# A change to a kernel

A Trainium2 kernel in raw Bass. Each change is traced through the code before it is run; then its result is given, and at the end why.

## The inputs

From the reference program:

~~~python
kernel_name = 'mk_dlrm_tower_d1_rec_r8_758a94'
~~~

The reference program's inputs, by name, type and shape:

~~~text
dense_ctx: float32 [2048, 16]
ids: int32 [2048, 40]
tbl_0: float32 [1000, 64]
tbl_1: float32 [1250, 64]
tbl_2: float32 [1000, 64]
tbl_3: float32 [12500, 64]
tbl_4: float32 [12500, 64]
tbl_5: float32 [1000, 64]
tbl_6: float32 [1000, 64]
tbl_7: float32 [1000, 64]
tbl_8: float32 [12500, 64]
tbl_9: float32 [12500, 64]
tbl_10: float32 [1000, 64]
tbl_11: float32 [125000, 64]
tbl_12: float32 [1250, 64]
tbl_13: float32 [125000, 64]
tbl_14: float32 [1000, 64]
tbl_15: float32 [1250, 64]
tbl_16: float32 [1250, 64]
tbl_17: float32 [1250, 64]
tbl_18: float32 [125000, 64]
tbl_19: float32 [12500, 64]
tbl_20: float32 [1000, 64]
tbl_21: float32 [12500, 64]
tbl_22: float32 [1250, 64]
tbl_23: float32 [1000, 64]
tbl_24: float32 [1000, 64]
tbl_25: float32 [12500, 64]
tbl_26: float32 [1000, 64]
tbl_27: float32 [1000, 64]
tbl_28: float32 [1000, 64]
tbl_29: float32 [12500, 64]
tbl_30: float32 [1000, 64]
tbl_31: float32 [1000, 64]
tbl_32: float32 [1000, 64]
tbl_33: float32 [1000, 64]
tbl_34: float32 [1000, 64]
tbl_35: float32 [1000, 64]
tbl_36: float32 [1000, 64]
tbl_37: float32 [1250, 64]
tbl_38: float32 [1250, 64]
tbl_39: float32 [1000, 64]
W_top1: float32 [796, 512]
b_top1: float32 [512]
W_top2: float32 [512, 256]
b_top2: float32 [256]
W_top3: float32 [256, 1]
L0_rec_W: float32 [780, 64, 64]
~~~

## The kernel

This version passes the check below. Parts that the changes do not touch are left out, as marked.

~~~python
from contextlib import ExitStack
import concourse.bass as bass
import numpy as np
from concourse import mybir
ALU = mybir.AluOpType
ACT = mybir.ActivationFunctionType
AX = mybir.AxisListType
F32 = mybir.dt.float32
I32 = mybir.dt.int32
P = 128
FIELDS, DIM = 40, 64
DUOS = FIELDS // 2
QUADS = DUOS // 4
BLOCK = 512
SUBS = BLOCK // P
NB = 4
H1, H2 = 512, 256
M1, M2 = H1 // P, H2 // P
MOVED = [0, 4, 4, 8, 8]
FOLD = 2 * 8
GROUP = 4
HALF = GROUP // 2
X_SLOTS = 24
ROW_SLOTS = 12
WF_SLOTS, WR_SLOTS = 4, 2
U_SLOTS = 3
FPROD_SLOTS = 9
Z_SPARE = 2
RPROD_SLOTS = {'V': 2, 'A': 3, 'P': 2}
HOT = 4
HOT_PARTS = 125
HOT_LOADS = [slice(0, 112), slice(112, 125)]
HOT_FIELDS = [2 * (DUOS - 1 - n) + par for n in range(HOT) for par in range(2)]
TABLE_ROWS = {32: 1000, 33: 1000, 34: 1000, 35: 1000, 36: 1000, 37: 1250, 38: 1250, 39: 1000}
HOT_SPLIT = [TABLE_ROWS[f] // HOT_PARTS for f in HOT_FIELDS]
HOT_AT = [DIM * sum(HOT_SPLIT[:i]) for i in range(len(HOT_SPLIT) + 1)]
HOT_STEPS = [(2 * n + par, c) for n in range(HOT) for c in range(max(HOT_SPLIT[2 * n:2 * n + 2]))
             for par in range(2) if c < HOT_SPLIT[2 * n + par]]
HOT_END = [max(i for i, (h, _) in enumerate(HOT_STEPS) if h // 2 == n) + 1 for n in range(HOT)]
HOT_SLOTS = 14
def standing_units():
    out = []
    for n in range(DUOS):
        if n % 2:
            out.append(("D", n, n - 1))
        out += [("F", n, k) for k in range(MOVED[n // 4], n)]
    return out
STANDING = standing_units()
CHUNKS_R = [(q, k) for q in range(QUADS) for k in range(MOVED[q])]
MOVING = [("R", c, s) for c in range(len(CHUNKS_R)) for s in range(SUBS)]
NF, NR = len(STANDING), len(MOVING)
NC = len(CHUNKS_R)
GROUPS = NF // GROUP
NT = 2 * NF
Z_TILES = 64
K_GROUPS = Z_TILES // (2 * GROUP)
ZF = -(-NT // Z_TILES)
Z_LAST = NT - Z_TILES * (ZF - 1)
R_PAIRS = NC * FOLD
ZR = -(-R_PAIRS // P)
ZK = ZF + ZR
ZB_SLOTS = ZR + 2
DENSE = 16
DENSE_CHUNK, DENSE_ROW = (ZF - 1, 96) if Z_LAST <= 48 else (ZK - 1, R_PAIRS % P)
assert Z_LAST <= 48 or 0 < DENSE_ROW <= P - DENSE
def z_rows(k):
    if k == DENSE_CHUNK:
        return DENSE_ROW + DENSE
    return P if k < ZF else min(P, R_PAIRS - P * (k - ZF))
def z_strips(k):
    return 3 if k == ZF - 1 == DENSE_CHUNK else 4
W1_COLS, W2_COLS = ZK * H1, M1 * H2
assert NF % GROUP == 0 and Z_TILES % (2 * GROUP) == 0
def pair_index(i, j):
    return i * (2 * FIELDS - i - 1) // 2 + j - i - 1
def z_place(t):
    k, r = divmod(t, Z_TILES)
    strips = z_strips(k)
    return k, r % strips, 2 * (r // strips)
def tile_pairs(f, half):
    kind, n, k = STANDING[f]
    if kind == "D":
        m = DUOS - 1 - (n - 1 if half == 0 else n)
        pair = (2 * m, 2 * m + 1)
        return (None, pair) if half == 0 else (pair, None)
    i, j = 2 * (DUOS - 1 - n) + half, 2 * (DUOS - 1 - k)
    return (i, j), (i, j + 1)
def moving_pair(c, half, e):
    q, k = CHUNKS_R[c]
    return 2 * (DUOS - 1 - 4 * q - e // 2) + e % 2, 2 * (DUOS - 1 - k) + half
def lay_standing(w):
    out = np.zeros((NF // HALF, P, HALF, P), np.float32)
    for f, (kind, _, _) in enumerate(STANDING):
        for half in range(2):
            for par, pair in enumerate(tile_pairs(f, half)):
                if pair is not None:
                    one = w[pair_index(*pair)]
                    out[f // HALF, half * DIM:(half + 1) * DIM, f % HALF, par * DIM:(par + 1) * DIM] = (
                        one.T if kind == "D" and half == 1 else one)
    return out.reshape(NF // HALF, P, HALF * P)
def lay_moving(w):
    out = np.zeros((NC, P, 8, DIM), np.float32)
    for c in range(NC):
        for half in range(2):
            for e in range(8):
                out[c, half * DIM:(half + 1) * DIM, e] = w[pair_index(*moving_pair(c, half, e))].T
    return out.reshape(NC, P, 8 * DIM)
def lay_mlp(w1, b1, w2, b2, w3):
    lay1 = np.zeros((P, ZK, H1), np.float32)
    for t in range(NT):
        k, strip, r = z_place(t)
        for par, pair in enumerate(tile_pairs(t // 2, t % 2)):
            if pair is not None:
                lay1[32 * strip + r + par, k] = w1[pair_index(*pair)]
    for c in range(NC):
        for a in range(FOLD):
            row = FOLD * c + a
            lay1[row % P, ZF + row // P] = w1[pair_index(*moving_pair(c, a // 8, a % 8))]
    n_pairs = FIELDS * (FIELDS - 1) // 2
    lay1[DENSE_ROW:DENSE_ROW + DENSE, DENSE_CHUNK] = w1[n_pairs:]
    lay2 = w2.reshape(M1, P, H2).transpose(1, 0, 2)
    return np.concatenate([lay1.reshape(P, -1), lay2.reshape(P, -1), b1.reshape(M1, P).T, b2.reshape(M2, P).T,
                           w3.reshape(M2, P).T], axis=1)
T_UNIT, T_SUMS, T_DUO, T_PASS, T_TURN = 0.846, 0.41 * GROUP, 0.44, 0.858, 0.17
T_PROD, T_VSUM, T_PART, T_COPY, T_RELU = 1.131, 1.127, 0.48, 0.58, 0.69
T_GATHER, T_ROWS, T_FOLD = 1.25, 2.5, 3.3
T_PACE, PACE_OVER, AHEAD_OF = 1.6, 4, 1.0
LAG_PE, LAG_DVE, LAG_ACT, LAG_POOL = 0.225, 0.15, 0.09, 0.08
T_FIRST = 4.3
T_HOT, T_BUILD, T_TABLE, T_TABLES = 0.423, 0.35, 5.5, 2.8
LEAD, LEAST, ROWS_LEAD = 4, 1, 5
STALL, GAP = 0.05, 0.2
MLP_GAP, MLP_PACE = 4, 14
AHEAD, BEHIND = 2, 6
A_MOST, P_MOST = 1.5, 1
def tail_of(b):
    return ([("zr", b, c) for c in range(ZR)] + [("l1", b, m) for m in range(M1)] +
            [("l2", b, m) for m in range(M2)] + [("l3", b, 0)])
class Plan:
    def __init__(self):
        self.order, self.pool, self.dve, self.act = [], [], [], []
        self.units, self.owner = [], {}
        self.pe_t, self.dve_t, self.act_t, self.pool_t = 0.0, 0.0, 0.0, T_FIRST
        self.prod_at, self.half_at, self.z_at = [], [], []
        self.rsum_at, self.copied, self.arrived, self.turned_at = {}, {}, {}, []
        self.bank_at = 0.0
        self.outstanding = {"A": [], "V": [], "P": []}
        self.queue = {e: [] for e in "VAP"}
        self.parts = []
        self.gathered, self.built = 2 * SUBS * HOT, 0
        self.gather_at, self.main_at, self.paced = [], [], 0
        self.need = 0
        self.f_units, self.r_units = [], []
        self.rows_of = {}
        self.mode = "main"
        self.steps_at, self.builds_at = [], []
        self.uses_f = {n: max(f for f, (_, m, k) in enumerate(STANDING) if n in (m, k)) for n in range(DUOS)}
        self.uses_r = {n: max([r for r, (_, c, _) in enumerate(MOVING) if CHUNKS_R[c][1] == n], default=-1)
                       for n in range(DUOS)}
        self.quad_r = {q: max([r for r, (_, c, _) in enumerate(MOVING) if CHUNKS_R[c][0] == q], default=-1)
                       for q in range(QUADS)}
    def rows_free(self, v):
        old = v - ROW_SLOTS
        if old < 0:
            return 0.0
        if old < HOT:
            return self.builds_at[-1] if len(self.builds_at) == len(HOT_STEPS) else None
        if old >= len(self.turned_at):
            return None
        b, n = divmod(old, DUOS)
        at = self.turned_at[old]
        r = self.quad_r[n // 4]
        if r >= 0:
            if NR * b + r >= len(self.r_units):
                return None
            at = max(at, self.prod_at[self.r_units[NR * b + r]])
        return at
    def run_pool(self, until):
        while self.pool_t < until:
            v, part = divmod(self.gathered, 2 * SUBS)
            free = self.rows_free(v) if v < DUOS * NB else None
            fold = self.queue["P"][0] if self.queue["P"] else None
            fold_at = max(self.pool_t, self.prod_at[fold]) if fold is not None else None
            hurry = v - self.need < ROWS_LEAD
            gather_at = None
            if free is not None:
                gather_at = max(self.pool_t, free)
                if len(self.gather_at) >= PACE_OVER:
                    gather_at = max(gather_at, self.gather_at[-PACE_OVER] + PACE_OVER * T_PACE)
            if gather_at is not None and (fold is None or gather_at <= fold_at and hurry or
                                          gather_at + T_GATHER < fold_at or gather_at <= fold_at):
                if gather_at >= until:
                    return
                after = 0 if v < DUOS else sum(at <= gather_at - AHEAD_OF for at in self.main_at)
                self.pool.append(("gather", v, part, after if after > self.paced else 0))
                self.paced = max(self.paced, after)
                self.gather_at.append(gather_at)
                self.pool_t = gather_at + (T_PACE if v < DUOS else T_GATHER)
                self.gathered += 1
                if part == 2 * SUBS - 1:
                    self.arrived[v] = self.pool_t + T_ROWS
            elif fold is not None:
                if fold_at >= until:
                    return
                self.fold()
            else:
                return
    def fold(self):
        u = self.queue["P"].pop(0)
        self.pool.append(("sum", u, 0, 0))
        self.pool_t = max(self.pool_t, self.prod_at[u]) + T_FOLD
        self.rsum_at[u] = self.pool_t + LAG_POOL
    def part(self):
        u, j = self.parts.pop(0)
        self.act.append(("part", u, j))
        self.act_t = max(self.act_t, self.prod_at[u]) + T_PART
        if j + 2 == FOLD:
            self.rsum_at[u] = self.act_t + LAG_ACT
    def run_act(self, until):
        while self.parts and max(self.act_t, self.prod_at[self.parts[0][0]]) < until:
            self.part()
    def do_act(self, what, ready, time):
        self.run_act(ready)
        self.act.append(what)
        self.act_t = max(self.act_t, ready) + time
        return self.act_t + LAG_ACT
    def vsum(self):
        u = self.queue["V"].pop(0)
        self.dve.append(("sum", u))
        self.dve_t = max(self.dve_t, self.prod_at[u] - LAG_DVE) + T_VSUM
        self.rsum_at[u] = self.dve_t + LAG_DVE
    def slot_free(self, e):
        mine = [u for u in self.r_units if self.owner[u] == e]
        if len(mine) < RPROD_SLOTS[e]:
            return 0.0
        u = mine[-RPROD_SLOTS[e]]
# ... lines 237 to 244 left out
    def take(self, u, ready):
        _, kind, n, _ = self.units[u]
        if kind == "R":
# ... lines 248 to 250 left out
            e = self.owner[u]
        while self.queue["V"] and max(self.dve_t, self.prod_at[self.queue["V"][0]] - LAG_DVE) + GAP <= ready:
            self.vsum()
        if kind == "R":
            mine = [w for w in self.r_units if self.owner[w] == e]
            if len(mine) >= RPROD_SLOTS[e]:
                old = mine[-RPROD_SLOTS[e]]
                while old not in self.rsum_at:
# ... lines 259 to 264 left out
                ready = max(ready, self.rsum_at[old])
            self.r_units.append(u)
            self.queue[e].append(u)
            if e == "A":
                self.parts += [(u, j) for j in range(0, FOLD, 2)]
        else:
            f = len(self.f_units)
            if f >= FPROD_SLOTS:
                ready = max(ready, self.half_at[(f - FPROD_SLOTS) // HALF])
# ... lines 274 to 277 left out
    def owner_of(self, u, ready):
        at = max(ready, self.dve_t)
        v = self.gathered // (2 * SUBS)
        lead = v - self.need
        idle = self.rows_free(v) is None if v < DUOS * NB else True
        backlog = len(self.parts) * T_PART + max(0.0, self.act_t - at)
        if self.slot_free("A") <= at and backlog <= A_MOST * T_PART * FOLD / 2:
            self.owner[u] = "A"
        elif self.slot_free("P") <= at and len(self.queue["P"]) < P_MOST and (lead >= ROWS_LEAD or idle):
            self.owner[u] = "P"
        else:
            self.owner[u] = "V"
        return self.owner[u]
    def turn_to(self, mode):
        if mode == "main":
            return 0.0
        if self.mode == mode == "sum":
            return 0.0
        return 2 * T_TURN if self.mode == "main" else T_TURN
    def duo_ready(self):
        v = len(self.turned_at)
        if v >= DUOS * NB:
            return None
        if v < HOT:
            return T_TABLE + T_TABLES * 2 * v
        if v not in self.arrived:
            return None
        if v >= X_SLOTS:
            b, n = divmod(v - X_SLOTS, DUOS)
            if NF * b + self.uses_f[n] >= len(self.f_units) or NR * b + self.uses_r[n] >= len(self.r_units):
                return None
        return max(self.arrived[v] + 0.06, self.bank_at)
    def do_duo(self):
        v = len(self.turned_at)
        b, n = divmod(v, DUOS)
        self.order.append(("duo", b, n))
        if v < HOT:
            self.dve.append(("hot", v))
            t = max(self.pe_t, self.bank_at)
            for i in range(HOT_END[v - 1] if v else 0, HOT_END[v]):
                while self.built < min(HOT_END[v] + HOT_SLOTS, len(HOT_STEPS)) and self.built <= i:
                    self.build()
                t = max(t, self.builds_at[i]) + T_HOT
                self.steps_at.append(t + LAG_PE)
            while self.built < min(HOT_END[v] + HOT_SLOTS, len(HOT_STEPS)):
                self.build()
            self.pe_t = t
        else:
            self.pe_t = max(self.pe_t + self.turn_to("turn"), self.duo_ready()) + T_DUO
        self.mode = "main" if v < HOT else "turn"
        self.turned_at.append(self.pe_t + LAG_PE)
        ready = self.turned_at[-1]
        if v >= X_SLOTS:
            old_b, old_n = divmod(v - X_SLOTS, DUOS)
            ready = max(ready, self.prod_at[self.f_units[NF * old_b + self.uses_f[old_n]]])
            if self.uses_r[old_n] >= 0:
                ready = max(ready, self.prod_at[self.r_units[NR * old_b + self.uses_r[old_n]]])
        self.copied[v] = self.bank_at = self.do_act(("copy", ("duo", b, n)), ready, T_COPY)
    def build(self):
        i = self.built
        ready = T_TABLE + T_TABLES * HOT_STEPS[i][0]
        if i >= HOT_SLOTS:
            ready = max(ready, self.steps_at[i - HOT_SLOTS])
        self.dve_t = max(self.dve_t, ready) + T_BUILD
        self.builds_at.append(self.dve_t + LAG_DVE)
        self.built += 1
    def do_sums(self, b, g):
        self.order.append(("sum", b, g))
        first = NF * b + GROUP * g
        t = self.pe_t + self.turn_to("sum")
        if g % K_GROUPS == 0 and self.z_at:
            t = max(t, self.z_at[-1])
        for h in range(2):
            t = max(t, self.prod_at[self.f_units[first + HALF * (h + 1) - 1]]) + T_SUMS / 2
            self.half_at.append(t + LAG_PE)
        self.pe_t, self.mode = t, "sum"
        if g % K_GROUPS == K_GROUPS - 1 or g == GROUPS - 1:
            k = g // K_GROUPS
            ready = self.half_at[-1]
            if b and k == Z_SPARE:
                ready = max(ready, self.done["l1", b - 1, M1 - 1])
            self.z_at.append(self.do_act(("z", b, k), ready, T_COPY))
    def step_ready(self, ev):
        what, b, n = ev
        at = self.bank_at
        if what == "zr":
            for u in self.r_units:
                if self.units[u][0] == b and FOLD * self.units[u][2] < P * (n + 1):
                    if u not in self.rsum_at:
                        return None
                    at = max(at, self.rsum_at[u])
        elif what == "l1":
            at = max(at, self.z_at[ZF * (b + 1) - 1]) if len(self.z_at) >= ZF * (b + 1) else None
        return at
    def do_step(self, ev):
        what, b, n = ev
        self.order.append(ev)
        if what == "zr":
            while self.step_ready(ev) is None:
                late = [u for u in self.r_units if u not in self.rsum_at and self.units[u][0] == b]
                e = self.owner[late[0]]
                if e == "A":
                    self.part()
                elif e == "V":
                    self.vsum()
                elif self.queue["P"]:
                    self.fold()
        passes = {"zr": T_DUO / T_PASS, "l1": ZK, "l2": M1, "l3": M2}[what]
        ready = self.step_ready(ev)
        self.pe_t = max(self.pe_t + self.turn_to("turn"), ready) + T_PASS * passes
        self.mode = "turn"
        self.done[ev] = self.pe_t + LAG_PE
        self.bank_at = self.do_act(("copy", ev), self.done[ev], T_COPY if what in ("zr", "l3") else T_RELU)
    def do_unit(self, unit):
        u = len(self.units)
        v = DUOS * unit[0] + (CHUNKS_R[unit[2]][1] if unit[1] == "R" else unit[2])
        t = max(self.pe_t, self.copied[v])
        if u >= U_SLOTS:
            at = self.prod_at[u - U_SLOTS]
            if at > t:
                t = at + 0.1
        self.units.append(unit)
        self.order.append(("unit", unit[0], u))
        self.pe_t, self.mode = t + T_UNIT, "main"
        self.main_at.append(self.pe_t)
        self.take(u, self.pe_t + LAG_PE)
    def run(self):
        self.done = {}
        sums, mlp, last_step = [], [], -MLP_PACE
        for b in range(NB):
            base, f, r = DUOS * b, 0, 0
            while f < NF or r < NR:
                self.need = base + STANDING[min(f, NF - 1)][1]
                self.run_pool(self.pe_t)
                self.run_act(self.pe_t)
                u = len(self.units)
                turned = len(self.turned_at)
                need = self.need
                ready_f = f < NF and need < turned
                ready_r = r < NR and base + CHUNKS_R[MOVING[r][1]][1] < turned and (
                    self.arrived.get(base + 4 * CHUNKS_R[MOVING[r][1]][0] + 3, 9e9) <= self.pe_t + 1)
                due = (f - 4) * NR / (NF - 8) - r
                relaxed = (self.slot_free("A") <= self.pe_t + T_UNIT and len(self.parts) <= 6) if ready_r else False
                if ready_r and (not ready_f or due >= BEHIND or due > 0 or due > -AHEAD and relaxed):
                    unit = (b, *MOVING[r])
                    if ready_f and 0 < due < BEHIND and not relaxed and len(self.queue["V"]) > 1:
                        unit = (b, *STANDING[f])
                elif ready_f:
                    unit = (b, *STANDING[f])
                else:
                    unit = None
                main_at = max(self.pe_t, self.prod_at[u - U_SLOTS] if u >= U_SLOTS else 0.0)
                stall = main_at - self.pe_t
                if unit:
                    v = base + (CHUNKS_R[unit[2]][1] if unit[1] == "R" else unit[2])
                    stall = max(stall, self.copied[v] - self.pe_t)
                sum_ready = None
                if sums:
                    last = NF * sums[0][0] + GROUP * sums[0][1] + GROUP - 1
                    sum_ready = self.prod_at[self.f_units[last]]
                duo_at = self.duo_ready()
                step_at = None
                if mlp and turned > need + LEAST:
                    step_at = self.step_ready(mlp[0])
                soon = self.pe_t + max(stall, 0.3)
                must_sum = sums and unit and unit[1] != "R" and (
                    len(self.f_units) + 1 - FPROD_SLOTS >= NF * sums[0][0] + GROUP * sums[0][1])
                must_step = mlp and any(ev[0] in ("zr", "l1") for ev in mlp) and sums and (
                    sums[0][1] >= K_GROUPS * (Z_SPARE + 1) - 1)
                if must_step:
                    what = "step"
                elif must_sum:
                    what = "sum"
                elif unit is None:
                    what = "duo" if duo_at is not None else "sum"
                    if duo_at is not None and sums and sum_ready < duo_at - 1:
                        what = "sum"
                elif turned < base + DUOS + LEAD and duo_at is not None and duo_at <= soon and turned <= need + LEAST and (
                        stall > STALL or turned <= need + 1 and f < NF and base + STANDING[min(f + 3, NF - 1)][1] >= turned):
                    what = "duo"
                elif step_at is not None and u - last_step >= MLP_PACE and step_at <= soon and (stall > 0 or self.mode != "main"):
                    what = "step"
                elif stall > STALL and sums and sum_ready <= soon:
                    what = "sum"
                elif stall > STALL and duo_at is not None and duo_at <= soon and turned <= need + LEAD:
                    what = "duo"
                elif stall > STALL and step_at is not None and step_at <= soon and u - last_step >= MLP_GAP:
                    what = "step"
                else:
                    what = "unit"
                if what == "sum":
                    sb, sg = sums.pop(0)
                    self.do_sums(sb, sg)
                    if sb == b - 1 and sg == GROUPS - 1:
                        mlp = tail_of(sb)
                elif what == "duo":
                    if duo_at is None:
                        raise ValueError("nothing can be done")
                    self.do_duo()
                elif what == "step":
                    ev = mlp.pop(0)
                    self.do_step(ev)
                    last_step = u if ev[0] != "zr" else last_step
                elif what == "unit":
                    if unit is None:
                        raise ValueError("nothing can be done")
                    self.do_unit(unit)
                    if unit[1] == "R":
                        r += 1
                    else:
                        f += 1
                        if f % GROUP == 0:
                            sums.append((b, f // GROUP - 1))
        for s in sums:
            self.do_sums(*s)
        for ev in tail_of(NB - 1):
            self.do_step(ev)
        while self.parts:
            self.part()
        while self.queue["V"]:
            self.vsum()
        while self.queue["P"]:
            self.fold()
        return self
PLAN = Plan().run()
ORDER, POOL, OWNER, ALL = PLAN.order, PLAN.pool, PLAN.owner, PLAN.units
F_UNITS = [u for u, (_, kind, _, _) in enumerate(ALL) if kind != "R"]
R_UNITS = [u for u, (_, kind, _, _) in enumerate(ALL) if kind == "R"]
F_AT = {u: f for f, u in enumerate(F_UNITS)}
R_AT = {u: r for r, u in enumerate(R_UNITS)}
SUMMED = {e: [u for u in R_UNITS if OWNER[u] == e] for e in "VAP"}
SUM_AT = {u: i for e in "VAP" for i, u in enumerate(SUMMED[e])}
TURN_AT = {ev: i for i, ev in enumerate(ev for ev in ORDER if ev[0] in ("duo", "zr", "l1", "l2", "l3"))}
def last_use(b, n):
    return max(u for u, (c, kind, m, k) in enumerate(ALL)
               if c == b and (n == CHUNKS_R[m][1] if kind == "R" else n in (m, k)))
LAST_USE = {(b, n): last_use(b, n) for b in range(NB) for n in range(DUOS)}
def last_rows_use(b, q):
    return max([u for u in R_UNITS if ALL[u][0] == b and CHUNKS_R[ALL[u][2]][0] == q], default=None)
ROWS_USE = {(b, q): last_rows_use(b, q) for b in range(NB) for q in range(QUADS)}
def dlrm_tower(nc, dense_t, ids, first_ids, tables, mlp_w, w_standing, w_moving, out):
    first_tail = TURN_AT["l1", NB - 1, 0]
    with ExitStack() as ctx:
        def sb(name, shape, dt=F32):
            return ctx.enter_context(nc.sbuf_tensor(name, shape, dt))
        def psum(name, shape):
            return ctx.enter_context(nc.psum_tensor(name, shape, F32))
        def sem(name):
            return ctx.enter_context(nc.semaphore(name))
        u_ps = psum("u_ps", [P, 2 * U_SLOTS, BLOCK])
        z_ps = psum("z_ps", [P, BLOCK])
        turn_ps = psum("turn_ps", [P, BLOCK])
        rows = sb("rows", [P, ROW_SLOTS, SUBS, P])
        x = sb("x", [P, X_SLOTS, BLOCK])
        wf_ring = sb("wf_ring", [P, WF_SLOTS, HALF * P])
        wr_ring = sb("wr_ring", [P, WR_SLOTS, 8 * DIM])
        fprod = sb("fprod", [P, FPROD_SLOTS, 2, BLOCK])
        rprod = {e: sb(f"rprod_{e}", [P, RPROD_SLOTS[e], 2, 8 * DIM]) for e in "VAP"}
        zb = sb("zb", [P, ZB_SLOTS, SUBS, P])
        acts = sb("acts", [P, ZK + Z_SPARE + M1 + M2, BLOCK])
        mlp_sb = sb("mlp_sb", [P, W1_COLS + W2_COLS + M1 + M2 + M2])
        ident = sb("ident", [P, P])
        ones = sb("ones", [P, 62])
        pause = sb("pause", [P, 2 * P])
        ids_all = sb("ids_all", [P, SUBS * NB, FIELDS], I32)
        row_of = sb("row_of", [P, 2, max(HOT_SPLIT)])
        z_sb = acts[:, 0:ZK + Z_SPARE, :]
        h1_sb = acts[:, ZK + Z_SPARE:ZK + Z_SPARE + M1, :]
        h2_sb = acts[:, ZK + Z_SPARE + M1:ZK + Z_SPARE + M1 + M2, :]
        hot = acts
        hot_ids = [(rows[:, h, :, :].rearrange("p s c -> p (s c)") if h < 4
                    else rprod["P"][:, (h - 4) // 2, (h - 4) % 2, :]) for h in range(2 * HOT)]
        y_row = h1_sb[0:1, 0, :]
        w1_sb = mlp_sb[:, 0:W1_COLS].rearrange("p (k n) -> p k n", k=ZK)
        w2_sb = mlp_sb[:, W1_COLS:W1_COLS + W2_COLS].rearrange("p (k n) -> p k n", k=M1)
        tables_sb = mlp_sb[0:HOT_PARTS, 0:HOT_AT[-1]]
        small = W1_COLS + W2_COLS
        b1_sb = mlp_sb[:, small:small + M1]
        b2_sb = mlp_sb[:, small + M1:small + M1 + M2]
        w3_sb = mlp_sb[:, small + M1 + M2:small + M1 + 2 * M2]
        ids_in = sem("ids_in")
        mlp_in = sem("mlp_in")
        hot_in = [sem(f"hot_in{h}") for h in range(2 * HOT)]
        hot_ids_in = [sem(f"hot_ids_in{h}") for h in range(2 * HOT)]
        hot_ids_known = sem("hot_ids_known")
        rows_known = sem("rows_known")
        hot_built = sem("hot_built")
# ... lines 565 to 584 left out
        def rows_turn(v):
            return v // ROW_SLOTS + (v % ROW_SLOTS >= HOT)
        def x_slot(b, n):
            return (DUOS * b + n) % X_SLOTS
        def z_slot(b, k):
            return (ZF * b + k) % (ZF + Z_SPARE) if k < ZF else k + Z_SPARE
        def zb_chunk(b, c):
            k, column = divmod(FOLD * c, P)
            return ZR * b + k, column
        def zb_free(engine, u):
            b, _, c, _ = ALL[u]
            k, _ = zb_chunk(b, c)
            if k >= ZB_SLOTS:
                engine.wait_ge(turned, TURN_AT["zr", *divmod(k - ZB_SLOTS, ZR)] + 1)
        def sums_at(u, first, count):
            b, _, c, s = ALL[u]
            k, column = zb_chunk(b, c)
            return zb[:, k % ZB_SLOTS, s, column + first:column + first + count]
        def products_of(u):
            e = OWNER[u]
            return rprod[e][:, SUM_AT[u] % RPROD_SLOTS[e]]
        block = ctx.enter_context(nc.Block())
        @block.sync
        def _(sp):
            sp.dma_start(ids_all[:], ids).then_inc(ids_in, 16)
            def load_standing(c):
                if c >= WF_SLOTS:
                    sp.wait_ge(mains_done, F_UNITS[HALF * (c - WF_SLOTS + 1) - 1] + 1)
                sp.dma_start(wf_ring[:, c % WF_SLOTS, :],
                             w_standing[c % (NF // HALF)]).then_inc(wf_in[c % WF_SLOTS], 16)
            def load_moving(c):
                if c >= WR_SLOTS:
                    sp.wait_ge(mains_done, R_UNITS[SUBS * (c - WR_SLOTS + 1) - 1] + 1)
                sp.dma_start(wr_ring[:, c % WR_SLOTS, :], w_moving[c % NC]).then_inc(wr_in[c % WR_SLOTS], 16)
            def load_table(h):
                f, at = HOT_FIELDS[h], HOT_AT[h]
                sp.dma_start(hot_ids[h].bitcast(I32),
                             first_ids[h:h + 1, :].partition_broadcast(P)).then_inc(hot_ids_in[h], 16)
                table = tables[f].rearrange("(p r) d -> p (r d)", p=HOT_PARTS)
                for parts in HOT_LOADS:
                    sp.dma_start(mlp_sb[parts, at:at + DIM * HOT_SPLIT[h]], table[parts, :]).then_inc(hot_in[h], 16)
            for h in range(4):
                load_table(h)
            for c in range(WF_SLOTS):
                load_standing(c)
            for h in range(4, 2 * HOT):
                load_table(h)
            for c in range(min(WR_SLOTS, NC)):
                load_moving(c)
            for u, (b, kind, _, _) in enumerate(ALL):
                if kind == "R" and R_AT[u] % SUBS == SUBS - 1:
                    if R_AT[u] // SUBS + WR_SLOTS < NC * NB:
                        load_moving(R_AT[u] // SUBS + WR_SLOTS)
# ... lines 638 to 640 left out
                if kind != "R" and F_AT[u] == 2 * GROUP:
                    sp.wait_ge(turned, TURN_AT["duo", 0, HOT - 1] + 1)
                    sp.dma_start(mlp_sb[:], mlp_w).then_inc(mlp_in, 16)
        @block.gpsimd
        def _(pool):
# ... lines 646 to 652 left out
            def gather(v, part, after):
                b, n = divmod(v, DUOS)
                par, s = divmod(part, SUBS)
                if ROW_SLOTS <= v < ROW_SLOTS + HOT and part == 0:
                    pool.wait_ge(hot_built, len(HOT_STEPS))
                    pool.sem_inc(rows_free, 1)
                elif v >= ROW_SLOTS and part == 0:
# ... lines 660 to 676 left out
            def sum_over_d(u):
                i = SUM_AT[u]
                of = products_of(u).rearrange("p h (e d) -> p (h e) d", d=DIM)
                pool.wait_ge(prods_done, u + 1)
                width, step = DIM // 2, 0
                while width > 1:
                    if step:
                        pool.wait_ge(fold_step, 5 * i + step)
                    nc.gpsimd.tensor_tensor(of[:, :, 0:width], of[:, :, 0:width], of[:, :, width:2 * width],
                                            ALU.add).then_inc(fold_step, 1)
                    width, step = width // 2, step + 1
                pool.wait_ge(fold_step, 5 * i + step)
                zb_free(pool, u)
                nc.gpsimd.tensor_tensor(sums_at(u, 0, FOLD).rearrange("p (a o) -> p a o", o=1),
                                        of[:, :, 0:1], of[:, :, 1:2], ALU.add).then_inc(r_sums["P"], 1)
# ... lines 692 to 698 left out
        def _(pe):
            def bank_for(ev, use):
                if use > first_tail:
                    return u_ps[:, use - first_tail - 1, :]
                if use:
                    pe.wait_ge(turn_read, use)
                return turn_ps
            def duo(b, n):
# ... lines 707 to 709 left out
                if v < HOT:
                    for i in range(HOT_END[v - 1] if v else 0, HOT_END[v]):
                        h, c = HOT_STEPS[i]
                        if c == 0:
                            pe.wait_ge(hot_in[h], 16 * len(HOT_LOADS))
                        pe.wait_ge(hot_built, i + 1)
                        at = HOT_AT[h] + DIM * c
# ... lines 717 to 720 left out
                    return
                pe.wait_ge(rows_in[v % ROW_SLOTS], 2 * 16 * SUBS * rows_turn(v))
                for s in range(SUBS):
                    op = pe.transpose(bank[:, s * P:(s + 1) * P], rows[:, v % ROW_SLOTS, s, :], ident[:])
                op.then_inc(turned, 1)
            copied = set()
            def unit(b, u):
# ... lines 728 to 754 left out
                op.then_inc(mains_done, 1)
            def sums(b, g):
                for t in range(2 * GROUP * g, 2 * GROUP * (g + 1)):
                    k, strip, row = z_place(t)
# ... lines 759 to 771 left out
            def turn_z(b, c):
                ev = ("zr", b, c)
                bank = bank_for(ev, TURN_AT[ev])
                columns = min(P, R_PAIRS - P * c)
                for e in "VAP":
                    before = [u for u in SUMMED[e] if ALL[u][0] < b or (ALL[u][0] == b and FOLD * ALL[u][2] < P * (c + 1))]
                    if before:
                        pe.wait_ge(r_sums[e], len(before))
                for s in range(SUBS):
                    op = pe.transpose(bank[0:columns, s * P:(s + 1) * P], zb[:, (ZR * b + c) % ZB_SLOTS, s, 0:columns], ident[:])
                op.then_inc(turned, 1)
            def layer_1(b, m):
                ev = ("l1", b, m)
                bank = bank_for(ev, TURN_AT[ev])
                if m == 0:
                    pe.wait_ge(mlp_in, 16)
                    pe.wait_ge(z_read, ZF * (b + 1))
                    if ZR:
                        pe.wait_ge(turn_read, TURN_AT["zr", b, ZR - 1] + 1)
                    pe.wait_ge(dense_in, 16 * (b + 1))
                for k in range(ZK):
# ... lines 793 to 796 left out
            def layer_2(b, m):
                ev = ("l2", b, m)
                bank = bank_for(ev, TURN_AT[ev])
                for k in range(M1):
                    if m == 0:
                        pe.wait_ge(turn_read, TURN_AT["l1", b, k] + 1)
                    op = pe.matmul(bank[:, :], w2_sb[:, k, m * P:(m + 1) * P], h1_sb[:, k, :], start=(k == 0),
                                   stop=(k == M1 - 1))
                op.then_inc(turned, 1)
            def layer_3(b):
                ev = ("l3", b, 0)
                bank = bank_for(ev, TURN_AT[ev])
                for k in range(M2):
                    pe.wait_ge(turn_read, TURN_AT["l2", b, k] + 1)
                    op = pe.matmul(bank[0:1, :], w3_sb[:, k:k + 1], h2_sb[:, k, :], start=(k == 0),
                                   stop=(k == M2 - 1))
                op.then_inc(turned, 1)
            pe.wait_ge(ident_done, 1)
            pe.wait_ge(ones_done, 1)
            for what, b, n in ORDER:
# ... lines 817 to 820 left out
                elif what == "sum":
                    sums(b, n)
                elif what == "zr":
                    turn_z(b, n)
                elif what == "l1":
                    layer_1(b, n)
                elif what == "l2":
                    layer_2(b, n)
                else:
                    layer_3(b)
        @block.vector
        def _(dve):
# ... lines 833 to 837 left out
            def build(i):
                h, c = HOT_STEPS[i]
                if c == 0:
                    dve.wait_ge(hot_ids_known, h + 1)
                if i >= HOT_SLOTS:
                    old = i - HOT_SLOTS
# ... lines 844 to 847 left out
                split = sorted(set(HOT_SPLIT)).index(HOT_SPLIT[h])
                nc.vector.tensor_scalar(hot[0:HOT_PARTS, i % HOT_SLOTS, :], hot_ids[h][0:HOT_PARTS, :],
                                        row_of[0:HOT_PARTS, split, c:c + 1], None,
                                        ALU.is_equal).then_inc(hot_built, 1)
            dve.wait_ge(rows_known, len(set(HOT_SPLIT)))
            built = 0
            def products(u):
# ... lines 855 to 857 left out
                if kind == "R":
# ... lines 859 to 863 left out
                    if (b, CHUNKS_R[n][0]) not in landed:
                        for slot in range(first, first + 4):
                            turn = rows_turn(DUOS * b + 4 * CHUNKS_R[n][0])
                            dve.wait_ge(rows_in[slot], 2 * 16 * SUBS * turn)
                        landed.add((b, CHUNKS_R[n][0]))
                    by = rows[:, first:first + 4, k, :].rearrange("p (o a) d -> p o a d", o=1)
# ... lines 870 to 880 left out
                    other = x[:, x_slot(b, k):x_slot(b, k) + 1, :].to_broadcast([P, 2, BLOCK])
                nc.vector.tensor_tensor(fprod[:, f % FPROD_SLOTS], u_ps[:, bank:bank + 2, :], other,
                                        ALU.mult).then_inc(prods_done, 1)
            def sum_over_d(u):
                zb_free(dve, u)
                dve.wait_ge(prods_done, u + 1)
                nc.vector.tensor_reduce(sums_at(u, 0, FOLD),
                                        products_of(u).rearrange("p h (e d) -> p (h e) d", d=DIM),
                                        AX.X, ALU.add).then_inc(r_sums["V"], 1)
            for what, u in PLAN.dve:
                if what == "prod":
                    products(u)
                elif what == "sum":
                    sum_over_d(u)
                else:
                    while built < min(HOT_END[u] + HOT_SLOTS, len(HOT_STEPS)):
                        build(built)
                        built += 1
        @block.scalar
        def _(act):
            def bank_of(ev):
                use = TURN_AT[ev]
                act.wait_ge(turned, use + 1)
                return turn_ps if use <= first_tail else u_ps[:, use - first_tail - 1, :]
            def load_dense(b):
                act.dma_start(z_sb[DENSE_ROW:DENSE_ROW + DENSE, z_slot(b, DENSE_CHUNK), :],
                              dense_t[:, BLOCK * b:BLOCK * (b + 1)]).then_inc(dense_in, 16)
            def duo(b, n):
                bank = bank_of(("duo", b, n))
                v = DUOS * b + n
                if v >= X_SLOTS:
                    act.wait_ge(prods_done, LAST_USE[divmod(v - X_SLOTS, DUOS)] + 1)
                nc.scalar.copy(x[:, v % X_SLOTS, :], bank[:, :]).then_inc(turn_read, 1)
                if v == HOT - 1:
                    load_dense(0)
            def sum_over_d(u, first):
                if first == 0:
                    zb_free(act, u)
                    act.wait_ge(prods_done, u + 1)
                of = products_of(u).rearrange("p h (e d) -> p (h e) d", d=DIM)
                for j in range(first, first + 2):
                    op = nc.scalar.activation(of[:, j, :], of[:, j, :], ACT.Copy,
                                              accum_out=sums_at(u, j, 1))
                if first + 2 == FOLD:
                    op.then_inc(r_sums["A"], 1)
            def move_z(b, k):
                act.wait_ge(sums_done, 2 * (GROUPS * b + min(K_GROUPS * (k + 1), GROUPS)))
                n_rows = DENSE_ROW if k == DENSE_CHUNK else P
                if b and k == Z_SPARE:
                    act.wait_ge(turned, TURN_AT["l1", b - 1, M1 - 1] + 1)
                nc.scalar.copy(z_sb[0:n_rows, z_slot(b, k), :], z_ps[0:n_rows, :]).then_inc(z_read, 1)
            def move_zr(b, c):
                bank = bank_of(("zr", b, c))
                columns = min(P, R_PAIRS - P * c)
                nc.scalar.copy(z_sb[0:columns, z_slot(b, ZF + c), :], bank[0:columns, :]).then_inc(turn_read, 1)
            def layer(ev):
                what, b, m = ev
                bank = bank_of(ev)
                if what == "l1":
                    if m == 0 and b == 0:
                        act.wait_ge(mlp_in, 16)
                    if m == 0 and b:
                        act.wait_ge(y_out, 16 * b)
                    nc.scalar.activation(h1_sb[:, m, :], bank[:, :], ACT.Relu,
                                         bias=b1_sb[:, m:m + 1]).then_inc(turn_read, 1)
                    if m == M1 - 1 and b + 1 < NB:
                        load_dense(b + 1)
                elif what == "l2":
                    nc.scalar.activation(h2_sb[:, m, :], bank[:, :], ACT.Relu,
                                         bias=b2_sb[:, m:m + 1]).then_inc(turn_read, 1)
                else:
                    nc.scalar.copy(y_row, bank[0:1, :]).then_inc(turn_read, 1)
                    act.wait_ge(turn_read, TURN_AT[ev] + 1)
                    act.dma_start(out.rearrange("n o -> o n")[:, BLOCK * b:BLOCK * (b + 1)],
                                  y_row).then_inc(y_out, 16)
            for h in range(2 * HOT):
                act.wait_ge(hot_ids_in[h], 16)
                nc.scalar.copy(hot_ids[h], hot_ids[h].bitcast(I32)).then_inc(hot_ids_known, 1)
            for what, *which in PLAN.act:
                if what == "part":
                    sum_over_d(*which)
                elif what == "z":
                    move_z(*which)
                else:
                    ev, = which
                    if ev[0] == "duo":
                        duo(*ev[1:])
                    elif ev[0] == "zr":
                        move_zr(*ev[1:])
                    else:
                        layer(ev)
            act.wait_ge(y_out, 16 * NB)
def kernel(**inputs):
    import concourse.bacc as bacc
    from concourse.bass_utils import run_bass_kernel_spmd
    nc = bacc.Bacc("TRN2", target_bir_lowering=False, num_devices=1)
    arrays = {}
    def dram(name, a):
        arrays[name] = np.ascontiguousarray(a)
        return nc.dram_tensor(name, a.shape, mybir.dt.from_np(arrays[name].dtype), kind="ExternalInput").ap()
    host = {k: np.asarray(v) for k, v in inputs.items()}
    batch, n_dense = host["dense_ctx"].shape
    assert batch == BLOCK * NB and n_dense == DENSE
    tables = [dram(f"in_tbl_{f}", host[f"tbl_{f}"]) for f in range(FIELDS)]
    ids = dram("in_ids", host["ids"].reshape(batch // P, P, FIELDS).transpose(1, 0, 2))
# ... lines 986 to 991 left out
    out = nc.dram_tensor("out_y", (batch, 1), F32, kind="ExternalOutput").ap()
# ... lines 993 to 996 left out
~~~

## The check

Each version is built for the chip and then run in the instruction-level simulator with its race detector on. The run must end, and the outputs must be finite and agree with the reference within bounds. A version can fail by a data race, a semaphore race, a deadlock, NaN or inf, wrong values, a read of memory that it has not written, or a refusal by the build. The simulator fills memory that was never written with NaN and refuses most reads of bytes that still belong to an earlier tile.

## Change 1, to the kernel above

~~~diff
--- before.py
+++ after.py
@@ -16,7 +16,7 @@
 NB = 4
 H1, H2 = 512, 256
 M1, M2 = H1 // P, H2 // P
-MOVED = [0, 4, 4, 8, 8]
+MOVED = [0, 4, 5, 7, 8]
 FOLD = 2 * 8
 GROUP = 4
 HALF = GROUP // 2
@@ -124,15 +124,15 @@
 T_UNIT, T_SUMS, T_DUO, T_PASS, T_TURN = 0.846, 0.41 * GROUP, 0.44, 0.858, 0.17
 T_PROD, T_VSUM, T_PART, T_COPY, T_RELU = 1.131, 1.127, 0.48, 0.58, 0.69
 T_GATHER, T_ROWS, T_FOLD = 1.25, 2.5, 3.3
-T_PACE, PACE_OVER, AHEAD_OF = 1.6, 4, 1.0
+T_PACE, PACE_OVER, AHEAD_OF = 1.6, 6, 1.0
 LAG_PE, LAG_DVE, LAG_ACT, LAG_POOL = 0.225, 0.15, 0.09, 0.08
 T_FIRST = 4.3
-T_HOT, T_BUILD, T_TABLE, T_TABLES = 0.423, 0.35, 5.5, 2.8
-LEAD, LEAST, ROWS_LEAD = 4, 1, 5
-STALL, GAP = 0.05, 0.2
-MLP_GAP, MLP_PACE = 4, 14
-AHEAD, BEHIND = 2, 6
-A_MOST, P_MOST = 1.5, 1
+T_HOT, T_BUILD, T_TABLE, T_TABLES = 0.423, 0.35, 6.0, 1.6
+LEAD, LEAST, ROWS_LEAD = 6, 3, 5
+STALL, GAP = 0.05, 0.5
+MLP_GAP, MLP_PACE = 6, 14
+AHEAD, BEHIND = 5, 10
+A_MOST, P_MOST = 1.5, 2
 def tail_of(b):
     return ([("zr", b, c) for c in range(ZR)] + [("l1", b, m) for m in range(M1)] +
             [("l2", b, m) for m in range(M2)] + [("l3", b, 0)])
@@ -902,6 +902,10 @@
                 use = TURN_AT[ev]
                 act.wait_ge(turned, use + 1)
                 return turn_ps if use <= first_tail else u_ps[:, use - first_tail - 1, :]
+            def convert_ids(n):
+                for h in range(2 * n, 2 * n + 2):
+                    act.wait_ge(hot_ids_in[h], 16)
+                    nc.scalar.copy(hot_ids[h], hot_ids[h].bitcast(I32)).then_inc(hot_ids_known, 1)
             def load_dense(b):
                 act.dma_start(z_sb[DENSE_ROW:DENSE_ROW + DENSE, z_slot(b, DENSE_CHUNK), :],
                               dense_t[:, BLOCK * b:BLOCK * (b + 1)]).then_inc(dense_in, 16)
@@ -911,6 +915,8 @@
                 if v >= X_SLOTS:
                     act.wait_ge(prods_done, LAST_USE[divmod(v - X_SLOTS, DUOS)] + 1)
                 nc.scalar.copy(x[:, v % X_SLOTS, :], bank[:, :]).then_inc(turn_read, 1)
+                if v + 2 < HOT:
+                    convert_ids(v + 2)
                 if v == HOT - 1:
                     load_dense(0)
             def sum_over_d(u, first):
@@ -953,9 +959,8 @@
                     act.wait_ge(turn_read, TURN_AT[ev] + 1)
                     act.dma_start(out.rearrange("n o -> o n")[:, BLOCK * b:BLOCK * (b + 1)],
                                   y_row).then_inc(y_out, 16)
-            for h in range(2 * HOT):
-                act.wait_ge(hot_ids_in[h], 16)
-                nc.scalar.copy(hot_ids[h], hot_ids[h].bitcast(I32)).then_inc(hot_ids_known, 1)
+            for n in range(2):
+                convert_ids(n)
             for what, *which in PLAN.act:
                 if what == "part":
                     sum_over_d(*which)
~~~

### Trace

1. The diff in order.
 - `MOVED` becomes `[0, 4, 5, 7, 8]`: it touches `STANDING`, `CHUNKS_R`, the weight layouts, and the reuse points of `rows` and `x`.
 - `PACE_OVER`, `T_TABLE`, `T_TABLES`, `LEAD`, `LEAST`, `GAP`, `MLP_GAP`, `AHEAD`, `BEHIND`, `P_MOST`: these alter `ORDER`, `POOL`, `OWNER`, `PLAN.dve` and `PLAN.act`.
 - `convert_ids(n)` is new on ScalarE: it touches `hot_ids`, `hot_ids_in`, `hot_ids_known`.
 - `duo` calls `convert_ids(v + 2)` when `v + 2 < HOT`.
 - The opening loop over eight ids becomes `convert_ids(0)` and `convert_ids(1)`.

2. Counts under the new `MOVED`. F units per quad of n are 6, 6, 38-20=18, 54-28=26, 70-32=38, which is 94; ten D units make NF=104. Before, it was 6+6+22+22+38=94, also 104. NC = 0+4+5+7+8 = 24, as before. So NT=208, ZF=4, Z_LAST=16, R_PAIRS=384, ZR=3, ZK=7, ZB_SLOTS=5. `NF % GROUP == 0` holds, and no tensor changes shape.

3. Is every field pair still covered once? For quad 2, F takes k from 5 to n-1 and the chunks take k=0..4; for quad 3, F takes k from 7 and the chunks k=0..6. `lay_standing`, `lay_moving` and `lay_mlp` all derive from `STANDING` and `CHUNKS_R` through `tile_pairs` and `moving_pair`, so weights follow the new split. A chunk holds one k and eight fields; nothing printed needs `MOVED` to be a multiple of four. R products take four row slots by quad, `rows[:, first:first + 4, k, :]`, which is independent of the chunk's k. Parts of `unit` and `products` are left out.

4. Reuse of `x`: `act.wait_ge(prods_done, LAST_USE[...] + 1)` is computed from `ALL`, with R and F uses both, so it follows the new order. `load_standing` and `load_moving` use `F_UNITS` and `R_UNITS` likewise. `zb_free` uses `TURN_AT`, and `turn_z` counts units per owner. The gather's waits are partly left out; `ROWS_USE` is likewise computed from the new plan.

5. Hot steps. `HOT_FIELDS` = 38,39,36,37,34,35,32,33, with splits 10,8,8,10,8,8,8,8. Steps per duo are 18,18,16,16, so `HOT_END` = 18, 36, 52, 68.

6. Could VectorE wait for ids that ScalarE converts only after something VectorE must do?
 - `("hot", 0)` builds 0..31: duos 0 and 1 only, so `hot_ids_known` must reach 4. The opening two calls give exactly 4. Builds 14..31 reuse slots of steps 0..17, all in PE's duo 0.
 - `("hot", 1)` builds 32..49; steps 36..49 use h=4,5 and need 5 and 6. These come from `convert_ids(2)` after duo 0's copy. That copy waits `turned` 1, which needs builds 0..17, already issued by `hot 0`. Slot reuse needs steps 18..35, in PE's duo 1, whose bank needs `turn_read` 1 from the same copy.
 - `("hot", 2)` builds 50..65; steps 52..65 use h=6,7 and need 7 and 8, from `convert_ids(3)` after duo 1's copy. That copy needs builds up to 35, issued by `hot 1`.
 - `("hot", 3)` builds 66 and 67, with nothing new.
 No cycle. The loop `while built < min(HOT_END[u] + HOT_SLOTS, ...)` sets these exact bounds.

7. Does ScalarE hang inside a conversion? It waits `hot_ids_in[4..7]`, loaded by `load_table(4..7)`. SP issues those after four standing loads with no wait, since `c >= WF_SLOTS` is false for them. It does not hang.

8. Are values of `hot_ids_known` still tied to the right h? All increments are on ScalarE in order h=0..7. The Trainium skill states that ScalarE's queue is strict FIFO, and each increment is attached to its producing copy. Each `hot_ids_in[h]` gets one DMA of 16, so its wait is a full count. The copy is the same in-place operand pair, SBUF to SBUF.

9. The ids now stay unconverted longer. Who else writes there? h=4..7 lie in `rprod["P"]`, both slots. A P product needs an R unit, hence quad 1 rows, duos 4..7. The planner's gathers start at 4.3 and pace at 1.6, so 32 of them plus `T_ROWS` put `arrived[7]` near 58, and R is admitted only from about 57. Hot duos end near 15.3, 23.8, 31.5 and 40 by the plan's arithmetic. Moreover F units 0..7 need duos 1..3, and F unit 8 has n=5. Thus `hot 3` precedes the first R product in VectorE's own order, and conversion precedes the builds by semaphore. `rows` slots 0..3 are refilled only after `pool.wait_ge(hot_built, len(HOT_STEPS))`.

10. Other overlays. `load_dense(0)` stays at `v == HOT - 1`, after `turned` covers every hot step. `mlp_sb` is overwritten only after SP waits for duo 3. Both stay ordered.

11. Can the retuned plan itself deadlock? The planner appends a gathered duo only once `arrived[v]` exists, folds only for taken units, and gather pacing from units already placed, so these edges point backwards. One edge is thinner: with `LEAST` = 3, an MLP step needs `turned > need + 3`, while `zb_free` at chunk 2 of batch 1 (k=5) waits for `zr` 0 of batch 0, at about r=64. Could `zr` be placed too late? `LEAD` = 6 lets up to six duos of the next batch be turned ahead, so early in a batch the condition can hold, and `zr` does not set `last_step`. `must_step` also forces it by group 23, which is later than r=64. The printed code does not settle the exact position, and part of `take` is left out. This stays a possible deadlock, not a demonstrated one.

12. Can the planner fail while being built? With no unit and no duo ready, it pops `sums`; an empty list would raise an exception. Around duo 7 up to two groups exist to fill the gap, so no failure follows from the numbers available.

13. The added conversion is correctly ordered, `MOVED` keeps all counts, and run-time waits are derived from the plan. The riskiest new access is the late conversion of h=4..7 in `rprod["P"]`; `dve.wait_ge(hot_ids_known, h + 1)` closes it. The residual risk is a `zr` step placed too late, or a planner exception. A pass is forecast.

Verdict before the run: it passes the check (chance of passing: 80 in 100).

### Result

The version deadlocked.

~~~text
DeadlockException: Deadlock detected!
simulate(): machine quiescent with 23 timeline(s) still parked — deadlock:
  Core 0: ACT waits for an instruction of its own.
  Core 0: ACT is stuck at I-14538 (Activation, kernel.py:950): y_out (Sem157) is 0 and must be >= 16. ACT I-16288 (DMACopy, kernel.py:960) would add 16, but comes 1610 instructions after this wait, on the same engine.
  Core 0: DVE is stuck at I-10726 (TensorTensor, kernel.py:870): r_sums_A (Sem152) is 154 and must be >= 155. ACT I-14542 (Activation, kernel.py:928) wou
~~~

## Trying a fix

ACT's line says `layer` for `l1` of batch 1, `m` 0, awaits `y_out` 16, which only batch 0's `l3` can supply. The DMA named, 1610 instructions later, is therefore likely a later batch's. `mlp` is popped in order, so `l1` can pass `l3` only where `mlp = tail_of(sb)` overwrites a remainder. `must_step` forces only `zr` and `l1`; leftover `l2` or `l3` steps are lost. `LEAST` = 3 now asks `turned > need + 3`, and `MLP_GAP` = 6 spaces steps wider; these likely starved them. DVE's cut line (154 of 155) is likely a consequence. A repair must place every tail step before the next tail. Forcing the whole tail before group 23 does it; appending would queue old steps before `zr`, which `zb_free` needs. The forcing also covers the final `tail_of(NB - 1)`.

~~~diff
--- before.py
+++ after.py
@@ -443,5 +443,5 @@
                 must_sum = sums and unit and unit[1] != "R" and (
                     len(self.f_units) + 1 - FPROD_SLOTS >= NF * sums[0][0] + GROUP * sums[0][1])
-                must_step = mlp and any(ev[0] in ("zr", "l1") for ev in mlp) and sums and (
+                must_step = mlp and sums and (
                     sums[0][1] >= K_GROUPS * (Z_SPARE + 1) - 1)
                 if must_step:
~~~

Group 23 cannot be popped while `mlp` holds anything, and group 25 follows it, so no tail is overwritten and `l3` of each batch precedes the next `l1`. Buffers and semaphores stay. The plan shifts from that point, so later batches get a new order; a `zr` placed after the chunk whose `zb_free` awaits it, or a final group summed before its batch ends, could still show. Batch 1's `zr` steps were placed before the stuck `l1`, which favours a pass. Chance of passing: 80 in 100.

The patched version passed the check.

The run confirms that the patched plan completes; it was not run on a chip. It does not single out `LEAST` or `MLP_GAP`. The patch cures the fault and keeps the change whole, but gives up placing late `l2` and `l3` steps after group 23.

## Why change 1 failed

A wait written as `16 * b` counts batches, so it is sound only if the plan holds every earlier batch's `l3` before it. That rests on the pending list being empty whenever it is replaced. Before the change nothing enforced this for `l2` and `l3`; only the timing that the old constants gave kept the list empty in time.

A chip would hang too: by the code the queue waits on its own later instruction, and the Trainium skill's page on debugging hangs lists unsatisfiable semaphore waits as a cause.

The trace in hindsight. Step 11 went wrong. It followed the delay caused by `LEAST` = 3, but asked only whether `zr` might come too late for `zb_free`, and weighed `must_step` only as the line that forces `zr`, by group 23. It did not ask what that line leaves unforced. No step visited `mlp = tail_of(sb)` or the ScalarE wait `act.wait_ge(y_out, 16 * b)`.

Step 13's "run-time waits are derived from the plan" assumed that the plan contains every event. Reading the overwrite beside `must_step` shows that late `l2` or `l3` steps vanish.

The late-`zr` deadlock of step 11 is not what the message reports, and the patched version passed with no separate guard against it. The counts in steps 2, 5 and 6 hold on recount, and the `convert_ids` change is not involved.

To carry over. When a change retunes a planner that delays queued steps, check every assignment that replaces the pending list, and check whether each engine wait that counts batches relies on a step that could be dropped.
